# Transformer block with linear attention and a quantised-grid feed-forward network

A Trainium2 kernel in raw Bass, and a series of changes to it. Each change is traced through the code, then its result is given.

Phase one runs over 16 chunks of 512 tokens in pairs: it normalises the input, forms queries, keys and values, applies the feature map, and accumulates one key-value product per sequence in PSUM. Phase two is a software pipeline in which `body(i)` finishes chunk `i - 1`, runs the feed-forward of chunk `i`, and prepares the attention output of chunk `i + 1` and the attention tiles of chunk `i + 2`. PE does matmuls and transposes; ScalarE copies high parts and evaluates exp and gelu; VectorE and GpSimd form low parts, norms and residuals; the sync queue loads and stores. The SBUF arenas `f_arena` and `r_arena` are carved twice, so phase-two buffers lie over phase-one buffers. All ordering between engines is by hand-placed semaphore waits, whose targets in the chunk loops grow with the chunk index.

## The inputs

The reference program's inputs, by name, type and shape:

~~~text
L0_attn_x: float32 [2, 4096, 256]
L0_attn_ln1_g: float32 [256]
L0_attn_ln1_b: float32 [256]
L0_attn_wq: float32 [256, 256]
L0_attn_wk: float32 [256, 256]
L0_attn_wv: float32 [256, 256]
L0_attn_wo: float32 [256, 256]
L0_attn_ln2_g: float32 [256]
L0_attn_ln2_b: float32 [256]
L0_attn_w1: float32 [256, 1024]
L0_attn_w2: float32 [1024, 256]
L0_ffn_CB: float32 [256, 256]
L0_ffn_SCB: float32 [256]
L0_ffn_bias: float32 [256]
~~~

## The kernel

This version passes the check below. Parts that the changes do not touch are left out, as marked.

~~~python
from contextlib import ExitStack
import concourse.bass as bass
from concourse import mybir
F32 = mybir.dt.float32
F32R = mybir.dt.float32r
I8 = mybir.dt.int8
I32 = mybir.dt.int32
ALU = mybir.AluOpType
ACT = mybir.ActivationFunctionType
AX = mybir.AxisListType
P = 128
D = 256
KT = D // P
FF = 1024
MT = FF // P
HEAD = 16
GH = P // HEAD
CHUNK = 512
TT = CHUNK // P
EPS = 1e-5
STEP = 0.1
KVW = P + 1
NDW = P + GH
SLOTS = 4
def wait(eng, sem, value):
    if isinstance(value, int) and value <= 0:
        return
    eng.wait_ge(sem, value)
def hold(eng, held):
    eng.sem_inc(held, 1)
def build(nc, x, ln1_g, ln1_b, wq, wk, wv, wo, ln2_g, ln2_b, w1, w2, cb, scb, bias, out):
    B, S, _ = x.shape
    CHUNKS = B * S // CHUNK
    PER_SEQ = S // CHUNK
    PAIRS = CHUNKS // 2
    x_v = x.rearrange("b s d -> (b s) d").rearrange("(c p j) d -> c p (j d)", p=P, j=TT)
    out_v = out.rearrange("b s d -> (b s) d").rearrange("(c p j) d -> c p (j d)", p=P, j=TT)
    CE = TT * D
    W1_AT, W2_AT, CB_AT = 0, KT * FF, KT * FF + MT * D
    W2ND = CB_AT + KT * D
    SLICES = PAIRS - 2
    SLICE = W2ND // SLICES
    ctx = ExitStack()
    with ctx:
        def sb(name, shape, dt=F32):
            return ctx.enter_context(nc.sbuf_tensor(name, shape, dt))
        def sem(name):
            return ctx.enter_context(nc.semaphore(name))
        def carve(arena):
            at = [0]
            def take(n):
                at[0] += n
                return arena[:, at[0] - n:at[0]]
            return take
# ... lines 55 to 82 left out
        h_bias = sb("w1_bias_in_steps", [P, MT])
        f_arena = sb("f32_arena", [P, 6 * CE + 4 * D + SLOTS * (D + KT * KVW) + W2ND])
        r_arena = sb("f32r_arena", [P, 10 * CE], F32R)
        take = carve(f_arena)
        x1 = [take(CE) for _ in range(2)]
        n1 = take(CE)
        a1 = take(CE)
        e_q, relu_q = take(CE), take(CE)
        e_k = [take(D) for _ in range(2)]
        relu_k = [take(D) for _ in range(2)]
        phi_k = [take(D) for _ in range(SLOTS)]
        v_one = [take(KT * KVW) for _ in range(SLOTS)]
        w_raw = take(W2ND)
        take = carve(f_arena)
        x2 = [take(CE) for _ in range(2)]
        n2t = take(CE)
        xz, xp, xb, ot = (take(CE) for _ in range(4))
        tf = [take(CHUNK) for _ in range(2)]
        scb_b, bias_b = take(D), take(D)
        take(KT * KVW * SLOTS - 2 * D)
        yb, at_, y2, nt = (take(CE) for _ in range(4))
        take = carve(r_arena)
        n_hi, n_lo = zip(*((take(CE), take(CE)) for _ in range(2)))
        wq_hi, wq_lo = take(KT * D), take(KT * D)
        wkv_hi, wkv_lo = take(KT * 2 * D), take(KT * 2 * D)
        take = carve(r_arena)
        h_hi, h_lo, s_hi, s_lo = (take(CE) for _ in range(4))
        t_hi, t_lo = [take(CHUNK) for _ in range(SLOTS)], [take(CHUNK) for _ in range(SLOTS)]
        s0_hi, s0_lo = take(CE), take(CE)
        def spare(c, n):
            return phi[:, (CHUNKS - 1 - c) * CE:(CHUNKS - 1 - c) * CE + n]
        wq_raw, wkv_raw, wo_raw, cb_raw = spare(3, KT * D), spare(2, KT * 2 * D), spare(1, KT * D), spare(0, KT * D)
        zeros = e_q
        psum = ctx.enter_context(nc.psum_tensor("psum", [P, 8, CHUNK], F32))
        def bank(b):
            return psum[:, b, :]
        TP, QB, PP, KV = 0, 2, 4, 6
        AB, BB, SA, SB2 = 0, 2, 4, 6
        def is_chunk(c, n):
            return isinstance(c, int) and c == n
        def of_chunk(c, usual, first):
            return first if is_chunk(c, 0) else usual
        def within(c):
            return not isinstance(c, int) or c < CHUNKS
# ... lines 127 to 140 left out
        def fm(a):
            return a.rearrange("p (k n) -> p k n", k=KT)
        def tm(a):
            return a.rearrange("p (j d) -> p j d", j=TT)
        def splits(it):
            return not isinstance(it, int) or it < SLICES
        def half_tm(a, h):
            return a[:, h * (CE // 2):(h + 1) * (CE // 2)]
        def half_fm(a, h):
            return fm(a)[:, :, h * (CHUNK // 2):(h + 1) * (CHUNK // 2)]
        def chunk(a, c, n=CE):
            return a[:, bass.ds(c * n, n)]
        block = ctx.enter_context(nc.Block())
        @block.sync
        def _(sp):
# ... lines 156 to 169 left out
            def load(c, p):
                sp.dma_start(x2[p], x_v[bass.ds(c, 1)].rearrange("a p n -> (a p) n")).then_inc(x2_loaded[p], 16)
            def store(c):
                sp.wait_ge(s["out_ready"], c + 2)
                sp.dma_start(out_v[bass.ds(c, 1)].rearrange("a p n -> (a p) n"), xb).then_inc(stored, 16)
# ... lines 175 to 185 left out
            with sp.Fori(2, CHUNKS // 2) as it:
                for p in range(2):
                    c = it * 2 + p
                    sp.wait_ge(s["xz_ready"], it * 2 + (p - 1))
                    load(c, p)
                    store(it * 2 + (p - 3))
# ... lines 192 to 198 left out
        def _(g):
            nc.gpsimd.memset(ident[:, :], 0.0).then_inc(s["ident_made"], 1)
            nc.gpsimd.memset(minus_half[:, :], -0.5).then_inc(s["half_made"], 1)
            g.wait_ge(s["ident_made"], 1)
            nc.gpsimd.affine_select(out=ident[:, :], in_=ident[:, :], compare_op=ALU.not_equal, fill=1.0, base=0,
                                    pattern=[[-1, P]], channel_multiplier=1).then_inc(s["ident_made"], 1)
            def power1(c, p):
                var = mv1[p][:, 1:2 * TT:2]
                wait(g, s["mv1_ready"], c + 1)
                hold(g, s["held_pool"])
                nc.gpsimd.tensor_scalar(u1[p][:, 0:TT], var, 1.0, EPS, ALU.mult, ALU.add)
                nc.gpsimd.tensor_scalar(u1[p][:, TT:2 * TT], var, 1.0 + EPS, EPS * EPS, ALU.mult, ALU.add).then_inc(s["u1_ready"], 1)
                g.wait_ge(s["u1_ready"], c + 1)
                if p == 0 and isinstance(c, int) and c == 0:
                    g.wait_ge(s["half_made"], 1)
                nc.gpsimd.tensor_tensor(sc1[p][:, 0:2 * TT], u1[p][:, :], minus_half[:, :], ALU.pow).then_inc(s["pow1"], 1)
            def low1(c, p):
                wait(g, s["hi1"], c + 1)
                wait(g, s["q_ready"], c)
                nc.gpsimd.tensor_tensor(n_lo[p], a1, n_hi[p].bitcast(F32), ALU.subtract).then_inc(s["lo1"], 1)
            g.sem_inc(s["out_ready"], 1)
            g.sem_inc(s["xb_ready"], 2)
            power1(0, 0)
            g.wait_ge(s["wkv_hi_done"], 1)
            nc.gpsimd.tensor_tensor(wkv_lo, wkv_raw, wkv_hi.bitcast(F32), ALU.subtract).then_inc(s["wkv_lo_done"], 1)
            power1(1, 1)
            nc.gpsimd.memset(mask[:, :], 1.0)
            nc.gpsimd.memset(mask8[:, :], 1.0).then_inc(s["masks_made"], 1)
            for n, sign in enumerate((1, -1)):
                g.wait_ge(s["masks_made"], n + 1)
# ... lines 229 to 233 left out
            g.wait_ge(s["wo_hi_done"], 1)
            nc.gpsimd.tensor_tensor(wo_lo[:, :], wo_raw, wo_hi[:, :].bitcast(F32), ALU.subtract).then_inc(s["wo_lo_done"], 1)
            def power(c, u, r, mv, ready, arg, done):
                wait(g, s[ready], c + 1)
                hold(g, s["held_pool"])
                nc.gpsimd.tensor_scalar(u[:, :], mv[:, 1:2 * TT:2], 1.0, EPS, ALU.mult, ALU.add).then_inc(s[arg], 1)
                g.wait_ge(s[arg], c + 1)
                nc.gpsimd.tensor_tensor(r[:, :], u[:, :], minus_half[:, 0:TT], ALU.pow).then_inc(s[done], 1)
            def first_norm(c, p, turn):
                wait(g, s["y_ready"], c)
                hold(g, s["held_pool"])
                nc.gpsimd.tensor_copy(st2[:, :], chunk(stats_all, c, 2 * TT)).then_inc(s["stats_now"], 1)
                g.wait_ge(s["stats_now"], c + 1)
                g.wait_ge(x2_loaded[p], turn * 16 + 16)
                wait(g, s["y2_ready"], c)
                hold(g, s["held_pool"])
                for j in range(TT):
                    i = nc.gpsimd.tensor_scalar(tm(yb)[:, j], tm(x2[p])[:, j], st2[:, j:j + 1], st2[:, TT + j:TT + j + 1],
                                                ALU.mult, ALU.add)
                i.then_inc(s["y_ready"], 1)
            def mlp_low(c, m):
                n = c * (MT // 2) + m // 2
                wait(g, s["t_hi_ready"], c * MT + (m + 1))
                nc.gpsimd.tensor_tensor(t_lo[m % SLOTS], tf[m % 2], t_hi[m % SLOTS].bitcast(F32), ALU.subtract).then_inc(s["t_lo_p"], 1)
            def body(i, p, turn, prv, main, nxt, nn):
                if main:
                    mlp_low(i, 0)
                if prv:
                    power(i - 1, u3, r3, mv3, "mv3_ready", "u3_ready", "pow3")
                if main:
                    wait(g, s["xp_ready"], i)
                    g.wait_ge(s["y2_ready"], i + 1)
                    nc.gpsimd.tensor_tensor(xz, x2[p], y2, ALU.add).then_inc(s["xz_ready"], 1)
                    mlp_low(i, 2)
                if nxt:
                    power(i + 1, u2, r2, mv2, "mv2_ready", "u2_ready", "pow2")
                if main:
                    mlp_low(i, 4)
                if nn:
                    first_norm(i + 2, p, turn + 1)
                if main:
                    mlp_low(i, 6)
                if prv:
                    wait(g, stored, i * 16)
                    nc.gpsimd.tensor_tensor(tm(xb), tm(xp), bias_b.unsqueeze(1).to_broadcast([P, TT, D]),
                                            ALU.add).then_inc(s["xb_ready"], 1)
                if prv:
                    g.wait_ge(s["ot_ready"], i + 2)
                    g.wait_ge(s["xb_ready"], i + 2)
                    nc.gpsimd.tensor_tensor(xb, ot, xb, ALU.add).then_inc(s["out_ready"], 1)
            def pair(it):
                for p in range(2):
                    c = it * 2 + p
                    if within(c + 1):
                        low1(c + 1, 1 - p)
                    if within(c + 3):
                        power1(c + 3, 1 - p)
# ... lines 291 to 302 left out
            g.wait_ge(loaded["scb"], 16)
            nc.gpsimd.tensor_scalar(scb_b, scb_b, 1.0 / 127.0, 0.0, ALU.mult, ALU.add).then_inc(s["scb_scaled"], 1)
            g.wait_ge(loaded["bias"], 16)
            body(0, 0, 0, False, True, True, True)
# ... lines 307 to 312 left out
            for h in range(2):
                g.wait_ge(s["mv_half"], h + 1)
                nc.gpsimd.tensor_scalar(u3[:, 2 * h:2 * h + 2], mv3[:, 4 * h + 1:4 * h + 4:2], 1.0, EPS, ALU.mult, ALU.add).then_inc(s["u_half"], 1)
                g.wait_ge(s["u_half"], h + 1)
                nc.gpsimd.tensor_tensor(r3[:, 2 * h:2 * h + 2], u3[:, 2 * h:2 * h + 2], minus_half[:, 0:2], ALU.pow).then_inc(s["pow_half"], 1)
            g.wait_ge(stored, CHUNKS * 16)
            for h in range(2):
                nc.gpsimd.tensor_tensor(half_tm(xb, h).rearrange("p (j d) -> p j d", j=TT // 2),
                                        half_tm(xp, h).rearrange("p (j d) -> p j d", j=TT // 2),
                                        bias_b.unsqueeze(1).to_broadcast([P, TT // 2, D]), ALU.add).then_inc(s["xb_half"], 1)
        @block.scalar
        def _(a):
# ... lines 325 to 342 left out
            a.wait_ge(loaded["ln"], 4 * 16)
            def gain(c, ready, src_bank, dst, row, done):
                wait(a, s[ready], c + 1)
                for k in range(KT):
                    i = act(fm(dst)[:, k], bank(src_bank + k), ACT.Identity,
                            scale=lnp[:, 2 * row * KT + k:2 * row * KT + k + 1],
                            bias=lnp[:, (2 * row + 1) * KT + k:(2 * row + 1) * KT + k + 1])
                i.then_inc(s[done], 1)
            def gain1(c):
                wait(a, s["hi1"], c)
                wait(a, s["lo1"], c)
                gain(c, "n1_turned", TP, a1, 0, "a1_ready")
# ... lines 355 to 362 left out
            def k_tile(c, j):
                t = c * TT + j
                pb = bank(PP + j % 2)
                a.wait_ge(s["kv_tile"], t + 1)
                a.wait_ge(s["phi_k_done"], t + (SLOTS - 1))
                act(e_k[j % 2], pb[:, 0:D], ACT.Exp)
                act(relu_k[j % 2], pb[:, 0:D], ACT.Relu).then_inc(s["exp_k"], 1)
                a.wait_ge(s["kv_done"], t + 1)
                act(v_one[j].rearrange("p (k n) -> p k n", k=KT)[:, :, 0:P],
                    pb[:, D:2 * D].rearrange("p (k n) -> p k n", k=KT), ACT.Copy).then_inc(s["kv_tile_read"], 1)
            def q_chunk(c):
                a.wait_ge(s["q_ready"], c + 2)
                wait(a, s["phi_q_ready"], c + 1)
                act(e_q, psum[:, QB:QB + KT, :].rearrange("p k n -> p (k n)"), ACT.Exp)
                act(relu_q, psum[:, QB:QB + KT, :].rearrange("p k n -> p (k n)"), ACT.Relu).then_inc(s["q_exp"], 1)
            def copy_phi(c):
                wait(a, s["num_tile"], c * TT)
                act(phi_now[:, :], chunk(phi, c), ACT.Copy).then_inc(s["phi_copied"], 1)
            def high(c, turned, b, done):
                b = of_chunk(c, b, AB)
                dst = s0_hi if done == "s_hi_a" and is_chunk(c, 0) else s_hi
                a.wait_ge(s[turned], c + 1)
                for k in range(KT):
                    act(fm(dst)[:, k], bank(b + k), ACT.Copy).then_inc(s[done], 1)
            def high_h(c):
                b = of_chunk(c, SB2, AB)
                a.wait_ge(s["n2_turned"], c + 1)
                wait(a, s["w1_tile"], c * MT)
                for k in range(KT):
                    act(fm(h_hi)[:, k], bank(b + k), ACT.Copy,
                        scale=lnp[:, 2 * KT + k:2 * KT + k + 1]).then_inc(s["h_hi_ready"], 1)
# ... lines 394 to 419 left out
            a.wait_ge(s["h_bias_ready"], 1)
            def quantise(c, m):
                a.wait_ge(s["w1_tile"], c * MT + (m + 1))
                act(k8[:, m % 2], bank(AB + m % 2), ACT.Identity, scale=1.0 / STEP,
                    bias=h_bias[:, m:m + 1]).then_inc(s["grid_ready"], 1)
            def gelu(c, m):
                n = c * MT + m
                a.wait_ge(s["grid_ready"], n + 3)
                wait(a, s["t_lo_p" if m % 2 == 0 else "t_lo_v"], c * (MT // 2) + m // 2)
                act(tf[m % 2], k8[:, m % 2], ACT.Gelu_apprx_tanh, scale=STEP)
                a.wait_ge(s["w2_tile"], n + 1)
                act(t_hi[m % SLOTS], k8[:, m % 2], ACT.Gelu_apprx_tanh, scale=STEP).then_inc(s["t_hi_ready"], 1)
            def mlp(c, m):
                quantise(c, m)
                gelu(c, m)
            def body(i, prv, main, nxt, nn, o_before_c):
                if main:
                    mlp(i, 0)
                    quantise(i, 1)
                if nxt:
                    wait(a, s["cb_done"], i + 1)
                    high(i + 1, "attn_turned", SB2, "s_hi_a")
                if main:
                    gelu(i, 1)
                    mlp(i, 2)
                    mlp(i, 3)
                if nn:
                    copy_phi(i + 2)
                if main:
                    mlp(i, 4)
                    quantise(i, 5)
                if prv:
                    a.wait_ge(s["o_done"], o_before_c)
                    high(i - 1, "n3_turned", SA, "s_hi_c")
                if main:
                    gelu(i, 5)
                    mlp(i, 6)
                    quantise(i, 7)
                if nxt:
                    high_h(i + 1)
                if main:
                    gelu(i, 7)
            body(0, False, True, True, True, 0)
            with a.Fori(1, CHUNKS - 2) as i:
                body(i, True, True, True, True, i + 2)
            body(CHUNKS - 2, True, True, True, False, CHUNKS)
            body(CHUNKS - 1, True, True, False, False, CHUNKS)
            a.wait_ge(s["cb_done"], CHUNKS + 1)
            for h in range(2):
                a.wait_ge(s["turned_half"], h + 1)
                act(half_fm(s_hi, h), bank(SA + h).rearrange("p (k n) -> p k n", k=KT), ACT.Copy).then_inc(s["s_hi_half"], 1)
        @block.vector
        def _(v):
            ve = nc.vector
            ve.memset(table_in[:, :], 0.0).then_inc(s["tables_ready"], 1)
            ve.memset(zeros[:, 0:KT * KVW], 0.0).then_inc(s["kv_zeroed"], 1)
            for t in v_one:
# ... lines 477 to 480 left out
            v.sem_inc(s["phi_q_ready"], 1)
            def stats(c, src, scratch, mv, first, done):
                sums(src, scratch, first)
                mean_var(c, scratch, mv, first, done)
            def sums(src, scratch, first):
                for j in range(TT):
                    i = ve.bn_stats(scratch[:, 6 * j:6 * j + 6], tm(src)[:, j])
                i.then_inc(s[first], 1)
            def mean_var(c, scratch, mv, first, done):
                v.wait_ge(s[first], c + 1)
                hold(v, s["held_vector"])
                for j in range(TT):
                    i = ve.bn_aggr(mv[:, 2 * j:2 * j + 2], scratch[:, 6 * j:6 * j + 6])
                i.then_inc(s[done], 1)
            def stats1(c, p, turn):
                v.wait_ge(x1_loaded[p], 16 * (turn + 1))
                stats(c, x1[p], bn, mv1[p], "bn1", "mv1_ready")
            def norm1(c, p):
# ... lines 499 to 505 left out
                ve.tensor_copy(chunk(stats_all, c, 2 * TT).rearrange("p (a j) -> p a j", a=2),
                               sc1[p][:, :].rearrange("p (a b j) -> p a b j", a=2, b=2)[:, :, 0])
                wait(v, s["n1_turned"], c)
                for j in range(TT):
                    i = ve.tensor_scalar(tm(n1)[:, j], tm(x1[p])[:, j], sc1[p][:, TT + j:TT + j + 1],
                                         sc1[p][:, 3 * TT + j:3 * TT + j + 1], ALU.mult, ALU.add)
                i.then_inc(s["n1_ready"], 1)
            def high1(c, p):
                v.wait_ge(s["a1_ready"], c + 1)
                wait(v, s["q_ready"], c)
                ve.tensor_copy(n_hi[p], a1).then_inc(s["hi1"], 1)
            def phi_key(c, j):
                t = c * TT + j
                v.wait_ge(s["exp_k"], t + 1)
                v.wait_ge(s["kv_done"], t + 1)
                ve.scalar_tensor_tensor(out=phi_k[j], in0=e_k[j % 2], scalar=1.0, in1=relu_k[j % 2],
                                        op0=ALU.min, op1=ALU.add).then_inc(s["phi_k_done"], 1)
            def phi_query(c):
                v.wait_ge(s["q_exp"], c + 2)
                ve.scalar_tensor_tensor(out=chunk(phi, c), in0=e_q, scalar=1.0, in1=relu_q,
                                        op0=ALU.min, op1=ALU.add).then_inc(s["phi_q_ready"], 1)
            def flag_column(first, n, col):
                ve.tensor_reduce(flag_cols[:, col:col + 1], flag_cols[:, first:first + n], AX.X, ALU.max).then_inc(s["flag_max"], 1)
            def flag_value(b, turns, done):
                v.wait_ge(s["flag_turned"], turns)
                ve.tensor_reduce(flags[0:1, turns - 1:turns], psum[0:1, b, 0:P], AX.X, ALU.max).then_inc(s[done], 1)
            stats1(0, 0, 0)
            v.wait_ge(s["wq_hi_done"], 1)
# ... lines 534 to 549 left out
            def finalize(seq):
                v.wait_ge(s["kv_done"], SLOTS + (seq + 1) * PER_SEQ * TT)
                src = bank(KV + seq)[:, 0:KT * KVW].rearrange("p (k n) -> p k n", k=KT)
                blocks = kv[:, seq * KT * NDW:(seq + 1) * KT * NDW].rearrange("p (k n) -> p k n", k=KT)
                ve.tensor_tensor(blocks[:, :, 0:P], src[:, :, 0:P], mask[:, :].unsqueeze(1).to_broadcast([P, KT, P]), ALU.mult)
                for k in range(KT):
                    i = ve.tensor_scalar(blocks[:, k, P:NDW], mask8[:, :], src[:, k, P:KVW], None, ALU.mult)
                i.then_inc(s["kv_ready"], 1)
            def attend(c, half):
                n = c * 2 + half
                b = of_chunk(c, SA, AB)
                src = [bank(b + r)[:, 0:KT * NDW].rearrange("p (k n) -> p k n", k=KT) for r in range(2)]
                dens = psum[:, b:b + 2, 0:KT * NDW].rearrange("p b (k n) -> p b k n", k=KT)[:, :, :, P:NDW]
                v.wait_ge(s["num_tile"], n * 2 + 2)
                ve.tensor_scalar(den[:, :].rearrange("p (b k h) -> p b k h", b=2, k=KT), dens, 1e-6, None,
                                 ALU.add).then_inc(s["den_plus"], 1)
                v.wait_ge(s["den_plus"], n + 1)
                ve.reciprocal(rden[:, :], den[:, :]).then_inc(s["den_inv"], 1)
                v.wait_ge(s["den_inv"], n + 1)
                wait(v, s["attn_turned"], c)
                for r in range(2):
                    ve.tensor_tensor(tm(at_)[:, 2 * half + r].rearrange("p (k h e) -> p k h e", k=KT, h=GH),
                                     src[r][:, :, 0:P].rearrange("p k (h e) -> p k h e", h=GH),
                                     rden[:, r * 2 * GH:(r + 1) * 2 * GH].rearrange("p (k h) -> p k h", k=KT)
                                     .unsqueeze(3).to_broadcast([P, KT, GH, HEAD]),
                                     ALU.mult).then_inc(s["attn_tile"], 1)
            def normalise(c, src, dst, mv, r, powered, done):
                v.wait_ge(s[powered], c + 1)
                for j in range(TT):
                    i = ve.tensor_scalar(tm(dst)[:, j], tm(src)[:, j], mv[:, 2 * j:2 * j + 1], r[:, j:j + 1],
                                         ALU.subtract, ALU.mult)
                i.then_inc(s[done], 1)
            def two(b):
                return psum[:, b:b + 2, :].rearrange("p k n -> p (k n)")
            def mlp_low(c, m):
                v.wait_ge(s["t_hi_ready"], c * MT + (m + 1))
                ve.tensor_tensor(t_lo[m % SLOTS], tf[m % 2], t_hi[m % SLOTS].bitcast(F32), ALU.subtract).then_inc(s["t_lo_v"], 1)
            def low(c, b, ready, done):
                hi_, lo_ = (s0_hi, s0_lo) if done == "s_lo_a" and is_chunk(c, 0) else (s_hi, s_lo)
                for k in range(KT):
                    v.wait_ge(s[ready], c * KT + (k + 1))
                    ve.tensor_tensor(fm(lo_)[:, k], bank(b + k), fm(hi_)[:, k].bitcast(F32), ALU.subtract).then_inc(s[done], 1)
            def attn_low(c):
                low(c, of_chunk(c, SB2, AB), "s_hi_a", "s_lo_a")
            def first_residual(c):
                v.wait_ge(s["o_done"], c + 1)
                v.wait_ge(s["y_ready"], c + 1)
                wait(v, s["xz_ready"], c)
                ve.tensor_tensor(y2, two(of_chunk(c, SB2, AB)), yb, ALU.add).then_inc(s["y2_ready"], 1)
                v.wait_ge(s["y2_ready"], c + 1)
                stats(c, y2, bn, mv2, "bn2", "mv2_ready")
            def norm2(c):
                v.wait_ge(s["mv2_ready"], c + 1)
                normalise(c, y2, n2t, mv2, r2, "pow2", "n2_ready")
            def low_h(c):
                b = of_chunk(c, SB2, AB)
                for k in range(KT):
                    v.wait_ge(s["h_hi_ready"], c * KT + (k + 1))
                    ve.scalar_tensor_tensor(out=fm(h_lo)[:, k], in0=bank(b + k), scalar=lnp[:, 2 * KT + k:2 * KT + k + 1],
                                            in1=fm(h_hi)[:, k].bitcast(F32), op0=ALU.mult,
                                            op1=ALU.subtract).then_inc(s["h_lo_ready"], 1)
            def body(i, prv, main, nxt, nn):
                if prv:
                    c = i - 1
                    v.wait_ge(s["w2_tile"], c * MT + (MT + SLOTS))
                    v.wait_ge(s["xz_ready"], c + 1)
                    v.wait_ge(s["xb_ready"], i + 1)
                    ve.tensor_tensor(xp, two(BB), xz, ALU.add).then_inc(s["xp_ready"], 1)
                    v.wait_ge(s["xp_ready"], c + 1)
                    sums(xp, bn_b, "bn3")
                if nxt:
                    attn_low(i + 1)
                if prv:
                    mean_var(i - 1, bn_b, mv3, "bn3", "mv3_ready")
                if main:
                    mlp_low(i, 1)
                if prv:
                    v.wait_ge(s["mv3_ready"], i)
                    normalise(i - 1, xp, nt, mv3, r3, "pow3", "n3_ready")
                if main:
                    mlp_low(i, 3)
                if nxt:
                    first_residual(i + 1)
                    norm2(i + 1)
                if prv:
                    low(i - 1, SA, "s_hi_c", "s_lo_c")
                if main:
                    mlp_low(i, 5)
                if prv:
                    v.wait_ge(s["cb_done"], i + 2)
                    wait(v, s["out_ready"], i)
                    ve.tensor_tensor(tm(ot), two(SA).rearrange("p (j d) -> p j d", j=TT),
                                     scb_b.unsqueeze(1).to_broadcast([P, TT, D]), ALU.mult).then_inc(s["ot_ready"], 1)
                if nn:
                    attend(i + 2, 0)
                if nxt:
                    low_h(i + 1)
                if main:
                    mlp_low(i, 7)
                if nn:
                    attend(i + 2, 1)
            def pair(it):
                for p in range(2):
                    c = it * 2 + p
                    phi_key(c, 0)
                    if is_chunk(c, CHUNKS - 1):
                        norm2(0)
                    if within(c + 1):
                        high1(c + 1, 1 - p)
                    phi_key(c, 1)
                    if p == 0 and splits(it):
                        cols = bass.ds(it * SLICE, SLICE)
# ... lines 662 to 707 left out
            body(CHUNKS - 1, True, True, False, False)
            v.wait_ge(s["xz_ready"], CHUNKS)
            v.wait_ge(s["xb_ready"], CHUNKS + 1)
            for h in range(2):
                v.wait_ge(s["w2_half"], h + 1)
                ve.tensor_tensor(half_tm(xp, h), bank(BB + h), half_tm(xz, h), ALU.add).then_inc(s["xp_half"], 1)
                v.wait_ge(s["xp_half"], h + 1)
                for j in (2 * h, 2 * h + 1):
# ... lines 716 to 741 left out
        def _(pe):
            def mm(out_, lhs, rhs, start, stop=True):
                return nc.tensor.matmul(out_, lhs, rhs, start=start, stop=stop, skip_group_check=True)
            def keep_warm(b, n):
                for _ in range(n):
                    mm(bank(b)[:, 0:P], ident[:, :], ident[:, :], start=True)
            def products(out_, terms, start):
                for n, (lhs, rhs) in enumerate(terms):
                    i = mm(out_, lhs, rhs, start=(start and n == 0), stop=(n == len(terms) - 1))
                return i
            def turn(src, b, done):
                for k in range(KT):
                    for j in range(TT):
                        i = nc.tensor.transpose(bank(b + k)[:, j * P:(j + 1) * P], tm(src)[:, j, k * P:(k + 1) * P], ident[:, :])
                i.then_inc(s[done], 1)
            def turn1(c):
                pe.wait_ge(s["n1_ready"], c + 1)
                wait(pe, s["a1_ready"], c)
                if is_chunk(c, CHUNKS - 2):
                    pe.wait_ge(s["attn_tile"], TT)
                if is_chunk(c, CHUNKS - 1):
                    pe.wait_ge(s["s_lo_a"], KT)
                turn(n1, TP, "n1_turned")
# ... lines 765 to 782 left out
            def phase1(exact):
# ... lines 784 to 800 left out
                def gather(c, seq, j):
                    t = c * TT + j
                    pe.wait_ge(s["phi_k_done"], t + (1 + SLOTS))
                    pe.wait_ge(s["kv_tile_read"], t + 3)
                    for k in range(KT):
                        i = mm(bank(KV + seq)[:, k * KVW:(k + 1) * KVW], phi_k[j][:, k * P:(k + 1) * P],
                               v_one[j][:, k * KVW:(k + 1) * KVW], start=False)
                    i.then_inc(s["kv_done"], 1)
                def query(c, p):
                    wait(pe, s["q_exp"], c + 1)
                    for m in range(KT):
                        cols = slice(m * P, (m + 1) * P)
                        terms = []
                        for k in range(KT):
                            h, l = fm(n_hi[p])[:, k], fm(n_lo[p])[:, k]
                            terms += [(wqh[:, k, cols], h), (wqh[:, k, cols], l)]
                            if not exact:
                                terms.append((wql[:, k, cols], h))
                        i = products(bank(QB + m), terms, True)
                    i.then_inc(s["q_ready"], 1)
# ... lines 821 to 861 left out
                pair(PAIRS - 1, B - 1)
            def attention(c, seq, half):
                b = of_chunk(c, SA, AB)
                if half == 0:
                    pe.wait_ge(s["phi_copied"], c + 1)
                    wait(pe, s["ot_ready"], c)
                for r in range(2):
                    j = 2 * half + r
                    if half == 1:
                        pe.wait_ge(s["attn_tile"], c * TT + (r + 1))
                    for k in range(KT):
                        cols = slice((seq * KT + k) * NDW, (seq * KT + k + 1) * NDW)
                        i = mm(bank(b + r)[:, k * NDW:(k + 1) * NDW], fm(phi_now[:, :])[:, k, j * P:(j + 1) * P], kv[:, cols], start=True)
                    i.then_inc(s["num_tile"], 1)
            def turn_attention(c):
                pe.wait_ge(s["attn_tile"], c * TT + TT)
                if is_chunk(c, 1):
                    pe.wait_ge(s["kv_ready"], B)
                wait(pe, s["h_lo_ready"], c * KT)
                turn(at_, of_chunk(c, SB2, AB), "attn_turned")
            def rows(b, hi, lo, wh, wl, narrow):
                for j in range(TT):
                    terms = []
                    for k in range(KT):
                        h, l = fm(hi)[:, k, j * P:(j + 1) * P], fm(lo)[:, k, j * P:(j + 1) * P]
                        terms += [(h, wh[:, k]), (l, wh[:, k])]
                        if narrow:
                            terms.append((h, wl[:, k]))
                    i = products(bank(b + j // 2)[:, (j % 2) * D:(j % 2 + 1) * D], terms, True)
                return i
            def attention_out(c):
                pe.wait_ge(s["s_hi_a"], c * KT + KT)
                pe.wait_ge(s["s_lo_a"], c * KT + KT)
                rows(of_chunk(c, SB2, AB), of_chunk(c, s_hi, s0_hi), of_chunk(c, s_lo, s0_lo), woh, wol, True).then_inc(s["o_done"], 1)
            def turn2(c):
                pe.wait_ge(s["n2_ready"], c + 1)
                pe.wait_ge(s["y2_ready"], c + 1)
                turn(n2t, of_chunk(c, SB2, AB), "n2_turned")
            def phase2(exact):
                def weight_terms(hi, lo, wh, wl):
                    terms = [(hi, wh), (lo, wh)]
                    return terms if exact else terms + [(hi, wl)]
                def up(c, m):
                    if m == 0:
                        pe.wait_ge(s["h_hi_ready"], c * KT + KT)
                        pe.wait_ge(s["h_lo_ready"], c * KT + KT)
                    pe.wait_ge(s["grid_ready"], c * MT + (m + 1))
                    cols = slice(m * P, (m + 1) * P)
                    terms = []
                    for k in range(KT):
                        h, l = fm(h_hi)[:, k], fm(h_lo)[:, k]
                        terms += [(w1h[:, k, cols], h), (w1h[:, k, cols], l)]
                        if not exact:
                            terms.append((w1l[:, k, cols], h))
                    products(bank(AB + m % 2), terms, True).then_inc(s["w1_tile"], 1)
                def down(c, m):
                    if m == 0:
                        wait(pe, s["xp_ready"], c)
                    pe.wait_ge(s["t_hi_ready"], c * MT + (m + 1))
                    pe.wait_ge(s["t_lo_p" if m % 2 == 0 else "t_lo_v"], c * (MT // 2) + (m // 2 + 1))
                    for j in range(TT):
                        h, l = (t[m % SLOTS][:, j * P:(j + 1) * P] for t in (t_hi, t_lo))
                        i = products(bank(BB + j // 2)[:, (j % 2) * D:(j % 2 + 1) * D],
                                     weight_terms(h, l, w2h[:, m], w2l[:, m]), m == 0 and j % 2 == 0)
                        if is_chunk(c, CHUNKS - 1) and m == MT - 1 and j % 2 == 1:
                            i.then_inc(s["w2_half"], 1)
                    if not (is_chunk(c, CHUNKS - 1) and m == MT - 1):
                        i.then_inc(s["w2_tile"], 1)
                def body(i, prv, main, nxt, attend_seq, attended):
                    if main:
                        up(i, 0)
                        up(i, 1)
                    if nxt:
                        turn_attention(i + 1)
                    if main:
                        up(i, 2)
                        up(i, 3)
                        down(i, 0)
                    if nxt:
                        attention_out(i + 1)
                    if main:
                        down(i, 1)
                        up(i, 4)
                        down(i, 2)
                        up(i, 5)
                    if prv:
                        pe.wait_ge(s["n3_ready"], i)
                        pe.wait_ge(s["attn_tile"], attended)
                        turn(nt, SA, "n3_turned")
                    if main:
                        down(i, 3)
                        up(i, 6)
                        down(i, 4)
                    if prv:
                        pe.wait_ge(s["s_hi_c"], i * KT)
                        pe.wait_ge(s["s_lo_c"], i * KT)
                        rows(SA, s_hi, s_lo, cbh, cbl, not exact).then_inc(s["cb_done"], 1)
                    up(i, 7)
                    if attend_seq is not None:
                        attention(i + 2, attend_seq, 0)
                    if nxt:
                        turn2(i + 1)
                    down(i, 5)
                    down(i, 6)
                    if attend_seq is not None:
                        attention(i + 2, attend_seq, 1)
                    down(i, 7)
                body(0, False, True, True, 0, 0)
                with pe.Fori(1, PER_SEQ - 2) as i:
                    body(i, True, True, True, 0, i * TT + 2 * TT)
                with pe.Fori(PER_SEQ - 2, CHUNKS - 2) as i:
                    body(i, True, True, True, 1, i * TT + 2 * TT)
                body(CHUNKS - 2, True, True, True, None, CHUNKS * TT)
                body(CHUNKS - 1, True, True, False, None, CHUNKS * TT)
                keep_warm(SB2, 16)
                pe.wait_ge(s["ot_ready"], CHUNKS + 1)
                for h in range(2):
                    pe.wait_ge(s["n_half"], h + 1)
# ... lines 980 to 997 left out
            def turn_flag(col, b):
                nc.tensor.transpose(bank(b)[0:1, 0:P], flag_cols[:, col:col + 1], ident[:, :]).then_inc(s["flag_turned"], 1)
            pe.wait_ge(s["flag_max"], 1)
            turn_flag(2 + SLICES, QB)
            def project_bias():
                pe.wait_ge(loaded["ln"], 4 * 16)
                pe.wait_ge(loaded["w1"], 16)
                w1 = w_raw[:, W1_AT:W2_AT].rearrange("p (k n) -> p k n", k=KT)
                for m in range(MT):
                    i = products(bank(PP + 1)[:, m:m + 1],
                                 [(w1[:, k, m * P:(m + 1) * P], lnp[:, 3 * KT + k:3 * KT + k + 1]) for k in range(KT)], True)
                i.then_inc(s["h_bias_turned"], 1)
# ... lines 1010 to 1025 left out
_INS = ['L0_attn_x', 'L0_attn_ln1_g', 'L0_attn_ln1_b', 'L0_attn_wq', 'L0_attn_wk', 'L0_attn_wv', 'L0_attn_wo',
        'L0_attn_ln2_g', 'L0_attn_ln2_b', 'L0_attn_w1', 'L0_attn_w2', 'L0_ffn_CB', 'L0_ffn_SCB', 'L0_ffn_bias']
def kernel(**inputs):
# ... lines 1029 to 1034 left out
    for name in _INS:
        a = _np.ascontiguousarray(inputs[name])
        arrays[f"in_{name}_dram"] = a
        args.append(nc.dram_tensor(f"in_{name}_dram", a.shape, _mybir.dt.from_np(a.dtype), kind="ExternalInput").ap())
    shape = inputs['L0_attn_x'].shape
    args.append(nc.dram_tensor("out_0_dram", shape, _mybir.dt.float32, kind="ExternalOutput").ap())
# ... lines 1041 to 1044 left out
~~~

## The check

Each version is built for the chip and then run in the instruction-level simulator with its race detector on. The run must end, and the outputs must be finite and agree with the reference within bounds. A version can fail by a data race (a PSUM bank conflict among them), a semaphore race, a deadlock, NaN or inf, wrong values, a read of memory that it has not written, or a refusal by the build. The simulator fills memory that was never written with NaN and refuses most reads of bytes that still belong to an earlier tile.

## Change 1, to the kernel above

~~~diff
--- before.py
+++ after.py
@@ -257,22 +257,22 @@
                 nc.gpsimd.tensor_tensor(t_lo[m % SLOTS], tf[m % 2], t_hi[m % SLOTS].bitcast(F32), ALU.subtract).then_inc(s["t_lo_p"], 1)
             def body(i, p, turn, prv, main, nxt, nn):
                 if main:
+                    wait(g, s["xp_ready"], i)
+                    g.wait_ge(s["y2_ready"], i + 1)
+                    nc.gpsimd.tensor_tensor(xz, x2[p], y2, ALU.add).then_inc(s["xz_ready"], 1)
                     mlp_low(i, 0)
                 if prv:
                     power(i - 1, u3, r3, mv3, "mv3_ready", "u3_ready", "pow3")
                 if main:
-                    wait(g, s["xp_ready"], i)
-                    g.wait_ge(s["y2_ready"], i + 1)
-                    nc.gpsimd.tensor_tensor(xz, x2[p], y2, ALU.add).then_inc(s["xz_ready"], 1)
                     mlp_low(i, 2)
                 if nxt:
                     power(i + 1, u2, r2, mv2, "mv2_ready", "u2_ready", "pow2")
                 if main:
                     mlp_low(i, 4)
+                if main:
+                    mlp_low(i, 6)
                 if nn:
                     first_norm(i + 2, p, turn + 1)
-                if main:
-                    mlp_low(i, 6)
                 if prv:
                     wait(g, stored, i * 16)
                     nc.gpsimd.tensor_tensor(tm(xb), tm(xp), bias_b.unsqueeze(1).to_broadcast([P, TT, D]),
@@ -446,19 +446,18 @@
                 if nn:
                     copy_phi(i + 2)
                 if main:
-                    mlp(i, 4)
-                    quantise(i, 5)
+                    quantise(i, 4)
                 if prv:
                     a.wait_ge(s["o_done"], o_before_c)
                     high(i - 1, "n3_turned", SA, "s_hi_c")
                 if main:
-                    gelu(i, 5)
+                    gelu(i, 4)
+                    mlp(i, 5)
                     mlp(i, 6)
-                    quantise(i, 7)
                 if nxt:
                     high_h(i + 1)
                 if main:
-                    gelu(i, 7)
+                    mlp(i, 7)
             body(0, False, True, True, True, 0)
             with a.Fori(1, CHUNKS - 2) as i:
                 body(i, True, True, True, True, i + 2)
@@ -573,10 +572,10 @@
                                      rden[:, r * 2 * GH:(r + 1) * 2 * GH].rearrange("p (k h) -> p k h", k=KT)
                                      .unsqueeze(3).to_broadcast([P, KT, GH, HEAD]),
                                      ALU.mult).then_inc(s["attn_tile"], 1)
-            def normalise(c, src, dst, mv, r, powered, done):
+            def normalise(c, src, mv, r, powered, done):
                 v.wait_ge(s[powered], c + 1)
                 for j in range(TT):
-                    i = ve.tensor_scalar(tm(dst)[:, j], tm(src)[:, j], mv[:, 2 * j:2 * j + 1], r[:, j:j + 1],
+                    i = ve.tensor_scalar(tm(nt)[:, j], tm(src)[:, j], mv[:, 2 * j:2 * j + 1], r[:, j:j + 1],
                                          ALU.subtract, ALU.mult)
                 i.then_inc(s[done], 1)
             def two(b):
@@ -600,7 +599,7 @@
                 stats(c, y2, bn, mv2, "bn2", "mv2_ready")
             def norm2(c):
                 v.wait_ge(s["mv2_ready"], c + 1)
-                normalise(c, y2, n2t, mv2, r2, "pow2", "n2_ready")
+                normalise(c, y2, mv2, r2, "pow2", "n2_ready")
             def low_h(c):
                 b = of_chunk(c, SB2, AB)
                 for k in range(KT):
@@ -625,25 +624,26 @@
                     mlp_low(i, 1)
                 if prv:
                     v.wait_ge(s["mv3_ready"], i)
-                    normalise(i - 1, xp, nt, mv3, r3, "pow3", "n3_ready")
+                    normalise(i - 1, xp, mv3, r3, "pow3", "n3_ready")
                 if main:
                     mlp_low(i, 3)
                 if nxt:
                     first_residual(i + 1)
-                    norm2(i + 1)
                 if prv:
                     low(i - 1, SA, "s_hi_c", "s_lo_c")
-                if main:
-                    mlp_low(i, 5)
+                if nxt:
+                    norm2(i + 1)
                 if prv:
                     v.wait_ge(s["cb_done"], i + 2)
                     wait(v, s["out_ready"], i)
                     ve.tensor_tensor(tm(ot), two(SA).rearrange("p (j d) -> p j d", j=TT),
                                      scb_b.unsqueeze(1).to_broadcast([P, TT, D]), ALU.mult).then_inc(s["ot_ready"], 1)
+                if main:
+                    mlp_low(i, 5)
+                if nxt:
+                    low_h(i + 1)
                 if nn:
                     attend(i + 2, 0)
-                if nxt:
-                    low_h(i + 1)
                 if main:
                     mlp_low(i, 7)
                 if nn:
@@ -896,7 +896,7 @@
             def turn2(c):
                 pe.wait_ge(s["n2_ready"], c + 1)
                 pe.wait_ge(s["y2_ready"], c + 1)
-                turn(n2t, of_chunk(c, SB2, AB), "n2_turned")
+                turn(nt, of_chunk(c, SB2, AB), "n2_turned")
             def phase2(exact):
                 def weight_terms(hi, lo, wh, wl):
                     terms = [(hi, wh), (lo, wh)]
@@ -942,25 +942,33 @@
                     if main:
                         down(i, 1)
                         up(i, 4)
-                        down(i, 2)
-                        up(i, 5)
                     if prv:
                         pe.wait_ge(s["n3_ready"], i)
                         pe.wait_ge(s["attn_tile"], attended)
                         turn(nt, SA, "n3_turned")
                     if main:
+                        down(i, 2)
+                        up(i, 5)
                         down(i, 3)
                         up(i, 6)
-                        down(i, 4)
                     if prv:
                         pe.wait_ge(s["s_hi_c"], i * KT)
                         pe.wait_ge(s["s_lo_c"], i * KT)
                         rows(SA, s_hi, s_lo, cbh, cbl, not exact).then_inc(s["cb_done"], 1)
-                    up(i, 7)
-                    if attend_seq is not None:
+                    if nxt and prv:
+                        turn2(i + 1)
+                        up(i, 7)
+                        down(i, 4)
+                        if attend_seq is not None:
+                            attention(i + 2, attend_seq, 0)
+                    elif nxt:
                         attention(i + 2, attend_seq, 0)
-                    if nxt:
+                        up(i, 7)
                         turn2(i + 1)
+                        down(i, 4)
+                    else:
+                        up(i, 7)
+                        down(i, 4)
                     down(i, 5)
                     down(i, 6)
                     if attend_seq is not None:
~~~

The change drops `n2t` from use, so that `norm2` and the third normalisation both write `nt` and both transposes read it, and it reorders phase-two work on four engines. Two things are to be checked: whether every write of `nt` follows the last read of what those bytes held, and whether the new orders leave no cycle of waits through `cb_done`, `t_hi_ready`, `t_lo_v` and `n2_turned`.

`nt` is columns 12,296 to 13,319 of `f_arena`, inside `w_raw`, which starts at 9,224. `splits(it)` ends the splitting of `w_raw` after pair 5. `norm2(0)` runs in pair 7 behind `high1` of chunk 15, whose `a1_ready` needs `gain1`, which waited for `lo1` at 15 from GpSimd's pair 6. In `body(0)`, `norm2(1)` follows `mlp_low(0, 3)`, hence `up(0, 0)`, `high_h(0)` and `n2_turned` at 1. Afterwards the third normalisation follows the previous body's `low_h(i)`, hence `n2_turned` at `i + 1`; `norm2(i + 1)` follows `low`, hence `high` and `n3_turned` at `i`. Each write of `nt` follows the reading transposes.

`ot` waits for `cb_done` from `rows`, behind `up(i, 6)` and `down(i, 3)`. These need `quantise(i, 4)` and `mlp_low(i, 3)`, ahead of the `high` and `low` that `rows` awaits. `mlp_low(i, 5)` needs `t_hi_ready` from `gelu(i, 5)`, ahead of `high_h`. `high_h` needs `turn2` and `up(i, 7)`, which need `norm2` and `quantise(i, 5)`. `gelu(i, 7)` needs `t_lo_v` from `mlp_low(i, 5)`, ahead of `low_h`. No wait leads back.

Verdict: it passes the check.

Result: the version passed the check.

## Change 2, on top of change 1

This one passes the check and is taken as given; a later change starts from it.

~~~diff
--- before.py
+++ after.py
@@ -95,7 +95,7 @@
         w_raw = take(W2ND)
         take = carve(f_arena)
         x2 = [take(CE) for _ in range(2)]
-        n2t = take(CE)
+        take(CE)
         xz, xp, xb, ot = (take(CE) for _ in range(4))
         tf = [take(CHUNK) for _ in range(2)]
         scb_b, bias_b = take(D), take(D)
~~~

## Change 3, on top of change 2

~~~diff
--- before.py
+++ after.py
@@ -269,10 +269,10 @@
                     power(i + 1, u2, r2, mv2, "mv2_ready", "u2_ready", "pow2")
                 if main:
                     mlp_low(i, 4)
-                if main:
-                    mlp_low(i, 6)
                 if nn:
                     first_norm(i + 2, p, turn + 1)
+                if main:
+                    mlp_low(i, 6)
                 if prv:
                     wait(g, stored, i * 16)
                     nc.gpsimd.tensor_tensor(tm(xb), tm(xp), bias_b.unsqueeze(1).to_broadcast([P, TT, D]),
@@ -446,7 +446,8 @@
                 if nn:
                     copy_phi(i + 2)
                 if main:
-                    quantise(i, 4)
+                    mlp(i, 4)
+                    quantise(i, 5)
                 if prv:
                     a.wait_ge(s["o_done"], o_before_c)
                     high(i - 1, "n3_turned", SA, "s_hi_c")
~~~

The change puts `first_norm` ahead of `mlp_low(i, 6)` on GpSimd and, on ScalarE, replaces `quantise(i, 4)` ahead of `high` with `mlp(i, 4)` and `quantise(i, 5)`. Two things are to be checked: whether each `body` raises `grid_ready` and `t_hi_ready` exactly as often as their waits count on, and whether the waits inside `first_norm` can be met before `mlp_low(i, 6)` has run.

`mlp(i, 4)` calls `quantise` and `gelu`, and `quantise(i, 5)` follows; the version it starts from already has `gelu(i, 4)` and `mlp(i, 5)` behind `high`. Each body now raises `grid_ready` and `t_hi_ready` nine times, while their waits count `MT`, eight, per chunk.

`first_norm(i + 2, p, turn + 1)` waits for `y_ready` from the previous `first_norm`, for `x2_loaded`, and for `y2_ready` at `i + 2` from `first_residual(i + 1)`, behind `mlp_low(i, 3)`. None needs `mlp_low(i, 6)`.

In `body(0)` both `gelu(0, 4)` calls write `tf[0]`. Both wait for `grid_ready` at 7, raised by `quantise(0, 4)` ahead of the first call, and `t_lo_p` at 2, from `mlp_low(0, 2)`. Between them stands only `quantise(0, 5)`, waiting for `up(0, 5)`, which needs `quantise(0, 3)`. No semaphore places the second write after the first, so they race. The Trainium skill's PSUM page calls ScalarE's queue strict FIFO, and both write equal values, so that pair alone is harmless on a chip. The second call's sixth `t_hi_ready` releases `mlp_low(0, 5)` before `gelu(0, 5)`, a real fault further down the queue.

Verdict: it fails with a data race.

Result: the version failed with a data race.

~~~text
RaceCondition: Single-core race (core 0)
WRITE(f32_arena) without proper synchronization with prior op WRITE(f32_arena) which is Activation instruction #298, but this WRITE is only synchronized with Activation instructions through #297.
Prior Instruction I-853 : ACT Activation wait:S[t_lo_p]>=2 out=[dt.float32@f32_arena_set+7168:[[13832, 128], [1, 512]]] in=[dt.int8@grid_index_set:[[1024, 128], [1, 512]], 0, 0.1, 0] func=ActivationFunctionType.Gelu_apprx_tanh 
Current Instruction I-860 : ACT Activation wait:S[t_lo_p]>=2 out=[dt.float32@f32_arena_set+7168:[[13832, 128], [1, 512]]] in=[dt.int8@grid_index_set:[[1024, 128], [1, 512]], 0, 0.1, 0] func=ActivationFunctionType.Gelu_apprx_tanh 
~~~

## Change 4, to the kernel above

~~~diff
--- before.py
+++ after.py
@@ -630,20 +630,21 @@
                     mlp_low(i, 3)
                 if nxt:
                     first_residual(i + 1)
-                    norm2(i + 1)
                 if prv:
                     low(i - 1, SA, "s_hi_c", "s_lo_c")
-                if main:
-                    mlp_low(i, 5)
+                if nxt:
+                    norm2(i + 1)
                 if prv:
                     v.wait_ge(s["cb_done"], i + 2)
                     wait(v, s["out_ready"], i)
                     ve.tensor_tensor(tm(ot), two(SA).rearrange("p (j d) -> p j d", j=TT),
                                      scb_b.unsqueeze(1).to_broadcast([P, TT, D]), ALU.mult).then_inc(s["ot_ready"], 1)
+                if main:
+                    mlp_low(i, 5)
+                if nxt:
+                    low_h(i + 1)
                 if nn:
                     attend(i + 2, 0)
-                if nxt:
-                    low_h(i + 1)
                 if main:
                     mlp_low(i, 7)
                 if nn:
~~~

The change reorders the VectorE `body`: `norm2(i + 1)` moves after `low`, `mlp_low(i, 5)` after the write of `ot`, and `low_h(i + 1)` before `attend(i + 2, 0)`. Two things are to be checked: whether `cb_done` can reach `i + 2` without `mlp_low(i, 5)`, and whether `h_hi_ready` can reach the count `low_h` awaits before `attend(i + 2, 0)` has run.

`ot` waits for `cb_done`, raised by `rows`, which stands behind `down(i, 3)`, `up(i, 6)` and `down(i, 4)` on PE. `down(i, 3)` asks for `t_lo_v` at `4i + 2`, from `mlp_low(i, 3)`. `up(i, 6)` asks for `grid_ready` from `quantise(i, 4)`. `down(i, 4)` asks for `t_lo_p` from GpSimd's `mlp_low(i, 4)`, behind a `power` that needs `mv2_ready` from `first_residual(i + 1)`. The `high` that `rows` awaits precedes `gelu(i, 5)`, and `low` precedes `ot`. `t_lo_v` at `4i + 3`, from `mlp_low(i, 5)`, is asked for by `gelu(i, 7)` and `down(i, 5)`, both later. `cb_done` arrives without it.

`low_h(i + 1)` waits for `h_hi_ready` at `2i + 3` and `2i + 4`. `high_h(i + 1)` raises these after `up(i, 7)` and `turn2(i + 1)`. PE reaches `turn2` behind `attention(i + 2, attend_seq, 0)`, which waits for `phi_copied` and `ot_ready`; its wait on `attn_tile` applies only under `half == 1`, and that call stands behind `turn2`. `norm2(i + 1)` and `ot` precede `low_h` on VectorE, so the count is reached before `attend(i + 2, 0)`.

Verdict: it passes the check.

Result: the version passed the check.
